# A change to a kernel

A Trainium2 kernel in raw Bass. Each change is traced through the code before it is run; then its result is given, and at the end why.

## The inputs

The reference program's inputs, by name, type and shape:

~~~text
x: float32 [8, 128, 128]
ctx_1024: float32 [8, 128, 128]
mask_Bx1xSxS2_if1: int32 [8, 1, 128, 128]
mask_BxSx1_ff1: float32 [8, 128, 1]
L0_xattn_Wv: float32 [128, 128]
L0_xattn_bv: float32 [128]
L0_xattn_Wk: float32 [128, 128]
L0_xattn_bk: float32 [128]
L0_xattn_Wq: float32 [128, 128]
L0_xattn_bq: float32 [128]
L0_xattn_Wo: float32 [128, 128]
L0_xattn_bo: float32 [128]
L0_xattn_rel_emb: float32 [128, 128]
L0_ffn_clip_x: float32 [1]
L0_ffn_clip_down: float32 [1]
L0_ffn_w_gate: float32 [352, 128]
L0_ffn_w_up: float32 [352, 128]
L0_ffn_w_down: float32 [128, 352]
L1_xattn_wq_w: float32 [128, 128]
L1_xattn_wq_b: float32 [128]
L1_xattn_wk_w: float32 [128, 128]
L1_xattn_wk_b: float32 [128]
L1_xattn_wv_w: float32 [128, 128]
L1_xattn_wv_b: float32 [128]
L1_xattn_wo_w: float32 [128, 128]
L1_xattn_wo_b: float32 [128]
L1_ffn_wqkv: float32 [2, 128, 1536]
L1_ffn_q_scale: float32 [2, 64]
L1_ffn_k_scale: float32 [2, 64]
L1_ffn_wo: float32 [2, 512, 128]
L1_ffn_ln_g: float32 [2, 128]
L1_ffn_ln_b: float32 [2, 128]
L1_ffn_w1: float32 [2, 128, 682]
L1_ffn_b1: float32 [2, 682]
L1_ffn_w2: float32 [2, 341, 128]
L1_ffn_b2: float32 [2, 128]
~~~

## The kernel

This version passes the check below. Parts that the changes do not touch are left out, as marked.

~~~python
from contextlib import ExitStack
import numpy as np
import concourse.bass as bass
from concourse import mybir
F32 = mybir.dt.float32
BF16 = mybir.dt.bfloat16
I32 = mybir.dt.int32
I8 = mybir.dt.int8
ALU = mybir.AluOpType
ACT = mybir.ActivationFunctionType
AX = mybir.AxisListType
P = 128
NB = 8
T = NB * P
H, D = 16, 8
G, HG = 2, 8
LH, LD = 8, 64
FT0 = (128, 128, 96)
I0 = sum(FT0)
FT1 = (128, 128, 85)
HID = sum(FT1)
QC = 8
NCH = P // QC
RING = 4
BANKS = 6
LAG = 4
EPS = 1e-5
MASKED = -float(2 ** 66)
BANDED = -float(2 ** 100)
QMAX = 127.0
SOFT = 1.0 / float(np.sqrt(np.float32(D)))
C_IDENT, C_SHIFT, C_BAND, C_ROWMASK, C_ROT, C_BANDX, C_END = 0, 128, 256, 384, 392, 648, 648 + 128
A_WQ, A_WK, A_WV, A_WO, A_BV, A_BO, A_BQK, A_REL, A_AM, A_END = 0, 256, 512, 640, 768, 896, 1024, 1028, 1028 + 512, 1548
B_WQ, B_WK, B_WV, B_WO, B_BV, B_BO, B_BQK, B_END = 0, 128, 256, 384, 512, 640, 768, 770
Q_WG, Q_WU, Q_WD, Q_CLIP, Q_END = 0, 384, 768, 1120, 1122
# ... lines 36 to 46 left out
def second_attention_pack(wq, wk, wv, wo, bq, bk, bv, bo):
    row = lambda b: np.broadcast_to(b, (P, P))
    return np.ascontiguousarray(np.concatenate([wq, wk, wv, wo, row(bv), row(bo), bq[:, None], bk[:, None]], 1))
# ... lines 50 to 69 left out
def build(nc, x_d, ctxT_d, maskT_d, const_d, l0_d, ffn0_d, l1_d, f_d, out_d):
    with ExitStack() as stack:
        def sb(name, shape, dt=F32):
            return stack.enter_context(nc.sbuf_tensor(name, [P, *shape], dt))
        sems = {}
        def sem(name):
            if name not in sems:
                sems[name] = stack.enter_context(nc.semaphore(name))
            return sems[name]
        X = sb("X", [NB, P])
        zv = sb("zv", [D + 1 + 2 * NB * H * (D + 1)])
        Y = sb("Y", [NB, P])
        ctxT = sb("ctxT", [T])
        YT = sb("YT", [T])
# ... lines 84 to 100 left out
        RSIZE = RING * 2 * NB * QC * HG
# ... lines 102 to 108 left out
        PT = sb("PT", [HG * NB * P])
        mneg = sb("mneg", [4, 4], BF16)
        O = sb("O", [NB, P])
        OT = sb("OT", [NB, P])
# ... lines 113 to 151 left out
        def view(base, at, *shape):
            size = int(np.prod(shape))
            names = "abcd"[:len(shape)]
            v = base[:, at:at + size]
            return v if len(shape) == 1 else v.rearrange(f"p ({' '.join(names)}) -> p {' '.join(names)}",
                                                         **dict(zip(names, shape)))
        Z = view(zv[:, :], 0, NB, P)
        VP0 = zv[:, :]
        ps = stack.enter_context(nc.psum_tensor("ps", [P, 8, 512], F32))
# ... lines 161 to 170 left out
        HG_ = view(big, 4096, 3, T)
        gelu = view(big, 7168, 4, 256)
        blkf = blk[:, :, :, :, :].rearrange("p a b c d -> p (a b c d)").bitcast(F32)
        OA = full[:, 3, :].rearrange("p (j c) -> p j c", j=2)
        OU = full[:, 3, 0:512].rearrange("p (j c) -> p j c", j=2)
        PA = (view(blkf, 4096, HG, NB, P), view(big, 0, HG, NB, P))
        VPAD = view(blkf, 0, D + 1 + 2 * NB * H * (D + 1))
        kblk = view(blkf, 4096, HG, NB, P)
        R = view(blkf, 0, 2, T)
        SQ = view(blkf, 4096, T)
        T2 = view(blkf, 5120, T)
        QT = view(blkf, 6144, 2, 4, P)
        KT = view(blkf, 7168, 2, 4, P)
        VL = view(blkf, 9216, 3, LH, LD)
        LOT = full[:, 0, 0:512].rearrange("p (a b) -> p a b", a=4)
        hT = full[:, 1, :].rearrange("p (n t) -> p n t", n=NB)
        def one_query_twice(c):
            g, q = c // NCH, (c % NCH) * QC
            src = (part, part1)[g][:, :, :].rearrange("p b (n t o) -> p (b n) t o", n=NB, o=1)
            return src[:, :, q:q + QC, :].to_broadcast([P, 2 * NB, QC, 2])
# ... lines 191 to 215 left out
        def _(pe):
            mm, tr = nc.tensor.matmul, nc.tensor.transpose
            def add(out, l, r, start=False):
                return mm(out, l, r, start=start, stop=False, skip_group_check=True)
            def transpose_norm(k, lo=0, hi=NB):
                for n in range(lo, hi):
                    pe.wait_ge(sem("y"), NB * k + n + 1)
                    i = tr(ps[:, 6 + n // 4, (n % 4) * P:(n % 4 + 1) * P], Y[:, n, :], ident)
                    if n % 4 == 3:
                        i.then_inc(sem("yT_ps"), 1)
            def project(wx, w, src, g, which):
                for c in range(2):
                    i = mm(ps[:, 2 * which + c, :], wx[:, w + P * g:w + P * (g + 1)],
                           src[:, 512 * c:512 * (c + 1)], start=True, stop=True)
                i.then_inc(sem("proj_ps"), 1)
            def second_keys(c):
                i = mm(ps[:, c, :], w_x1[:, B_WK:B_WK + P], ctxT[:, 512 * c:512 * (c + 1)], start=True, stop=True)
                if c == 1:
                    i.then_inc(sem("proj_ps"), 1)
            def values(c, bank, w):
                for n in range(4 * c, 4 * c + 4):
                    i = mm(ps[:, bank, (n % 4) * P:(n % 4 + 1) * P], ctxT[:, P * n:P * (n + 1)],
                           w, start=(n % 4 == 0), stop=True, skip_group_check=True)
                i.then_inc(sem("v_ps"), 1)
            def turn_first_o(h):
                pe.wait_ge(sem("o_norm"), 3 + h)
                for n in range(4 * h, 4 * h + 4):
                    i = tr(ps[:, h, (n % 4) * P:(n % 4 + 1) * P], O[:, n, :], ident)
                i.then_inc(sem("oT_ps"), 1)
            def project_first_o(h):
                pe.wait_ge(sem("oT"), 1 + h)
                for n in range(4 * h, 4 * h + 4):
                    i = mm(ps[:, 2 + h, (n % 4) * P:(n % 4 + 1) * P], OT[:, n, :], w_x[:, A_WO:A_WO + P],
                           start=(n % 4 == 0), stop=True, skip_group_check=True)
                i.then_inc(sem("wo_ps"), 1)
            def turn_second_o(h):
                pe.wait_ge(sem("o_norm"), 8 + 4 * h)
                if h == 1:
                    pe.wait_ge(sem("zT"), 1)
                for n in range(4 * h, 4 * h + 4):
                    i = tr(ps[:, 7, (n % 4) * P:(n % 4 + 1) * P], O[:, n, :], ident)
                i.then_inc(sem("oT_ps"), 1)
            def project_second_o(h):
                pe.wait_ge(sem("oT"), 3 + h)
                for n in range(4 * h, 4 * h + 4):
                    i = mm(ps[:, 7, (n % 4) * P:(n % 4 + 1) * P], OT[:, n, :], w_x1[:, B_WO:B_WO + P],
                           start=(n % 4 == 0), stop=True, skip_group_check=True)
                i.then_inc(sem("wo_ps"), 1)
# ... lines 264 to 300 left out
            def turn_last_chunk(c):
                pe.wait_ge(sem("st_copied"), c + 1)
                pe.wait_ge(sem("expd"), c - 4)
                for j in range(4):
                    i = tr(last_turned[:, P * j:P * (j + 1)], St_b[:, c % 4, P * j:P * (j + 1)], ident_b[:, :])
                i.then_inc(sem("last_turned"), 1)
            def shift_chunk(c):
                pe.wait_ge(sem("chunk_max"), c + 1)
                for j in range(4):
                    i = add(ps[:, c % BANKS, P * j:P * (j + 1)],
                            mneg[:, c % 4, j:j + 1].to_broadcast([P, P]), negid_b[:, :])
                i.then_inc(sem("shifted"), 1)
# ... lines 313 to 327 left out
            def turn_outputs_back(g, c):
                pe.wait_ge(sem("oa_taken"), 2 * g + c + 1)
                for k in range(4):
                    i = tr(ps[:, 6 + c, P * k:P * (k + 1)], OA[:, c, P * k:P * (k + 1)], ident)
                i.then_inc(sem("oa_back"), 1)
# ... lines 333 to 373 left out
            def unread(n, bank):
                for k in range(n):
                    mm(ps[:, bank, :], ident_b[:, :], rel3[:, 0, :, :].rearrange("p g c -> p (g c)"), start=True, stop=True)
            def spread_max(k):
                pe.wait_ge(sem("pmax"), k + 1)
                mm(ps[:, 5, 0:P], pmax[:, k:k + 1].to_broadcast([P, P]), ident, start=True, stop=True).then_inc(sem("spread"), 1)
# ... lines 380 to 414 left out
            def turn_rows1(h):
                for n in range(4 * h, 4 * h + 4):
                    pe.wait_ge(sem("y"), 2 * NB + n + 1)
                    i = tr(ps[:, 6 + h, (n % 4) * P:(n % 4 + 1) * P], Y[:, n, :], ident)
                i.then_inc(sem("yT_ps"), 1)
            def queries1(h):
                pe.wait_ge(sem("yT"), 5 + h)
                mm(ps[:, (4, 7)[h], :], w_x1[:, B_WQ:B_WQ + P], YT[:, 512 * h:512 * (h + 1)], start=True, stop=True)\
                    .then_inc(sem("proj_ps"), 1)
# ... lines 424 to 438 left out
            def turn1(u):
                pe.wait_ge(sem("exp1"), u + 1)
                for c in range(2):
                    if u >= 1:
                        pe.wait_ge(sem("pt1"), 2 * (u - 1) + c + 1)
                    for j in range(4):
                        i = tr(ps[:, 4 + c, P * j:P * (j + 1)], S1[:, u % 2, P * (4 * c + j):P * (4 * c + j + 1)], ident)
                    i.then_inc(sem("turned1"), 1)
# ... lines 447 to 470 left out
            def turn_first_z():
                pe.wait_ge(sem("res_added"), 5)
                for n in range(4):
                    pe.wait_ge(sem("z_in"), n + 1)
                    i = tr(ps[:, 7, n * P:(n + 1) * P], Z[:, n, :], ident)
                i.then_inc(sem("zT_ps"), 1)
            def turn_second_z():
                pe.wait_ge(sem("lexp"), 4)
                for n in range(4, NB):
                    pe.wait_ge(sem("z_in"), n + 1)
                    i = tr(ps[:, 4, (n % 4) * P:(n % 4 + 1) * P], Z[:, n, :], ident)
                i.then_inc(sem("zT_ps"), 1)
            def turn_next_z(i, q):
                j = q % 4
                pe.wait_ge(sem("z_down"), q + 1)
                pe.wait_ge(sem("lexp"), 2 * i + 2)
                for n in range(2):
                    t = tr(ps[:, 4, P * n:P * (n + 1)], Z[:, 2 * j + n, :], ident)
                t.then_inc(sem("zT_ps"), 1)
# ... lines 490 to 516 left out
            def score_band(i):
                if i >= 1:
                    pe.wait_ge(sem("lexp"), 2 * i)
                for c in range(2):
                    for s in range(2):
                        d, r = 64 * s, 64 * ((s + c) % 2)
                        add(ps[d:d + 64, 3 + c, :], ident_b[r:r + 64, r:r + 64],
                            band_b[r:r + 64, c, :].rearrange("p (o k) -> p o k", o=1).to_broadcast([64, 4, P]), start=True)
            def score(i):
                score_band(i)
                score_heads(i)
            def score_heads(i):
                pe.wait_ge(sem("kT"), i + 1)
                for h in range(LH):
                    d, j = 64 * (h % 2), h // 2
                    m = add(ps[:, 3 + h % 2, P * j:P * (j + 1)], QT[d:d + 64, i % 2, j, :], KT[d:d + 64, i % 2, j, :])
                m.then_inc(sem("lscores"), 1)
# ... lines 534 to 543 left out
            def turn_p_half(i, c):
                if i + 1 < 2 * NB:
                    pe.wait_ge(sem("kT"), i + 2)
                pe.wait_ge(sem("p_norm"), 2 * i + c + 1)
                for j in range(4):
                    t = tr(ps[:, 5 + c, P * j:P * (j + 1)], S1[:, i % 2, P * (4 * c + j):P * (4 * c + j + 1)], ident)
                t.then_inc(sem("pT_ps"), 1)
            def turn_p(i):
                turn_p_half(i, 0)
                turn_p_half(i, 1)
# ... lines 554 to 562 left out
            def shift_tokens(i, q):
                j = q % 4
                pe.wait_ge(sem("z"), 2 * q + 2)
                pe.wait_ge(sem("lexp"), 2 * i + 1 if i < 2 * NB else 4 * NB)
                if i >= 2 * NB:
                    pe.wait_ge(sem("yT"), 6 + q)
                mm(ps[:, 3, 0:P].rearrange("p (n e) -> p n e", n=2), const[:, C_SHIFT:C_SHIFT + P],
                   Z[:, 2 * j:2 * j + 2, 64:128], start=True, stop=True).then_inc(sem("shift_ps"), 1)
            def turn_norm(i, q):
                j = q % 4
                pe.wait_ge(sem("lexp"), 2 * i + 1 if i < 2 * NB else 4 * NB)
                for n in range(2):
                    pe.wait_ge(sem("y"), 3 * NB + 2 * q + n + 1)
                    t = tr(ps[:, 3, P * n:P * (n + 1)], Y[:, 2 * j + n, :], ident)
                t.then_inc(sem("yT_ps"), 1)
            def hidden_third(q, t, first):
                l, j = divmod(q, 4)
                r = FT1[t]
                for m in range(2):
                    x = mm(ps[0:r, first + t, 256 * m:256 * (m + 1)],
                           w_f[:, l, F_W1 + HID * m + P * t:F_W1 + HID * m + P * t + r],
                           YT[:, 256 * j:256 * (j + 1)], start=(m == 0), stop=True, skip_group_check=True)
                x.then_inc(sem("w1_ps"), 1)
            def hidden_wait(i, q):
                pe.wait_ge(sem("yT"), 7 + q)
                pe.wait_ge(sem("rotated"), min(i + 3, 2 * NB))
                pe.wait_ge(sem("qkv_read"), min(i + 3, 2 * NB))
                if hidden_done[0]:
                    pe.wait_ge(sem("ghid"), 3 * hidden_done[0])
                hidden_done[0] += 1
            def last_hidden():
                pe.wait_ge(sem("yT"), 14)
                pe.wait_ge(sem("loT"), 2 * NB)
                for t in range(3):
                    hidden_third(7, t, 4)
# ... lines 598 to 606 left out
            def down(i, q):
                l, j = divmod(q, 4)
                pe.wait_ge(sem("ghid"), 3 * q + 3)
                pe.wait_ge(sem("z"), min(i - 1, 2 * NB))
                if i > 2 * NB:
                    pe.wait_ge(sem("result"), q - 4)
# ... lines 613 to 681 left out
                    pe.wait_ge(sem("halves"), 1)
# ... lines 683 to 698 left out
                    pe.wait_ge(sem("halves"), q + 2)
# ... lines 700 to 708 left out
            def quarter_hidden_tile(i):
# ... lines 710 to 717 left out
                pe.wait_ge(sem("yT"), 7 + q)
                pe.wait_ge(sem("qkv_read"), min(i + 3, 2 * NB))
                if hidden_done[0]:
                    pe.wait_ge(sem("ghid"), 3 * hidden_done[0])
# ... lines 722 to 739 left out
            pe.wait_ge(sem("halves"), 7)
# ... lines 741 to 747 left out
            pe.wait_ge(sem("halves"), 8)
# ... lines 749 to 754 left out
        def _(dve):
            v = nc.vector
            done = [0]
            def step(i):
                i.then_inc(sem("dve_steps"), 1)
                done[0] += 1
            def settle():
                dve.wait_ge(sem("dve_steps"), done[0])
            def norm(k, src, dst, name, lo=0, hi=NB):
                moments(k, src, lo, hi)
                normalise(k, src, dst, name, lo, hi)
            step(v.memset(mv[:, :, 2:3], EPS))
            settle()
            def moments(k, src, lo, hi):
                for n in range(lo, hi):
                    step(v.bn_stats(stats[:, n, :], src[:, n, :]))
                settle()
                for n in range(lo, hi):
                    step(v.bn_aggr(mv[:, n, 0:2], stats[:, n, :]))
                settle()
                v.tensor_reduce(ve[:, lo:hi], mv[:, lo:hi, 1:3], AX.X, ALU.add).then_inc(sem("ln_var"), 1)
            def normalise(k, src, dst, name, lo, hi):
                dve.wait_ge(sem("ln_var"), k + 1)
                dve.wait_ge(sem("ln_root"), k + 1)
                newton(ve[:, lo:hi], r0[:, lo:hi], nt[:, :, lo:hi], rstd[:, lo:hi])
                for n in range(lo, hi):
                    v.tensor_scalar(dst[:, n, :], src[:, n, :], mv[:, n, 0:1], rstd[:, n:n + 1],
                                    ALU.subtract, ALU.mult).then_inc(sem(name), 1)
# ... lines 783 to 855 left out
            def add_projection(a, c):
                dve.wait_ge(sem("bias_added"), a + 1)
                dve.wait_ge(sem("wo_ps"), 2 * a + c + 1)
                x = X[:, 4 * c:4 * c + 4, :]
                v.tensor_tensor(x, ps[:, (2 + c, 7)[a], :].rearrange("p (n e) -> p n e", n=4), x, ALU.add)\
                    .then_inc(sem("res_added"), 1)
                dve.wait_ge(sem("res_added"), 4 * a + c + 1)
            def quantise(src, inv, tmp, out, name):
                step(v.tensor_scalar(tmp, src, inv, None, ALU.mult))
                settle()
                v.tensor_copy(out, tmp).then_inc(sem(name), 1)
# ... lines 867 to 950 left out
                    split_query_step(c - 2)
                if c in (6, 8, 10):
                    settle()
                    split_key_step((c - 6) // 2)
                if c == NCH + 1:
                    dve.wait_ge(sem("clip_exp"), 1)
                    step(v.tensor_scalar(sig[:, :], clipe[:, :], 1.0, None, ALU.add))
                    settle()
                    step(v.reciprocal(sig[:, :], sig[:, :]))
                if c in (18, 19, 20, 21, 22, 24, 25):
                    quantise_weight((18, 19, 20, 21, 22, 24, 25).index(c))
            divide(0, 1)
            divide(1, 0)
            divide(1, 1)
            add_projection(0, 0)
            moments(1, X, 0, 4)
            add_projection(0, 1)
            normalise(1, X, Y, "y", 0, 4)
            def largest_row(c):
                dve.wait_ge(sem("y"), NB + 4 * c + 4)
                step(v.tensor_reduce(ymax[:, c:c + 1], Y[:, 4 * c:4 * c + 4, :], AX.XY, ALU.max, apply_absolute_value=True))
            moments(2, X, 4, NB)
            largest_row(0)
            normalise(2, X, Y, "y", 4, NB)
            largest_row(1)
            settle()
            v.tensor_tensor(pmax[:, 0:1], ymax[:, 0:1], ymax[:, 1:2], ALU.max).then_inc(sem("pmax"), 1)
            def activation_scale(k):
                dve.wait_ge(sem("spread"), k + 1)
                step(v.tensor_reduce(gmax[:, k:k + 1], ps[:, 5, 0:P], AX.X, ALU.max))
                settle()
                step(v.tensor_scalar(asc[:, k:k + 1], gmax[:, k:k + 1], sig[:, k:k + 1], 1.0 / QMAX, ALU.mult, ALU.mult))
                settle()
                step(v.reciprocal(ainv[:, k:k + 1], asc[:, k:k + 1]))
                settle()
            activation_scale(0)
            for c in range(2):
                dve.wait_ge(sem("yT"), 3 + c)
                v.tensor_scalar(int8[:, c, :], YT[:, 512 * c:512 * (c + 1)], ainv[:, 0:1], None, ALU.mult).then_inc(sem("x_int8"), 1)
            dve.wait_ge(sem("x_int8"), 2)
            v.tensor_copy(xq[:, 512:1024], int8[:, 1, :]).then_inc(sem("xq_last"), 1)
            v.tensor_scalar(gusc[:, :], wsc[:, 0:6], asc[:, 0:1], None, ALU.mult).then_inc(sem("gu_scale"), 1)
            dve.wait_ge(sem("gu_scale"), 1)
            for u in range(6):
                c, t, r = u // 3, u % 3, FT0[u % 3]
                h = HID0[0:r, t, 512 * c:512 * (c + 1)]
                dve.wait_ge(sem("silu"), u + 1)
                v.scalar_tensor_tensor(h, ps[0:r, 2 * (u % 2) + 1, :], gusc[0:r, 3 + t:4 + t], silu[0:r, u % 2, :],
                                       ALU.mult, ALU.mult).then_inc(sem("hid"), 1)
                dve.wait_ge(sem("hid"), u + 1)
                step(v.tensor_reduce(hmax[0:r, u:u + 1], h, AX.X, ALU.max, apply_absolute_value=True))
            settle()
            v.tensor_reduce(pmax[:, 1:2], hmax[:, :], AX.X, ALU.max).then_inc(sem("pmax"), 1)
            activation_scale(1)
            for c in range(2):
                for t, r in enumerate(FT0):
                    v.tensor_scalar(int8[0:r, 3 * c + t, :], HID0[0:r, t, 512 * c:512 * (c + 1)], ainv[0:r, 1:2], None, ALU.mult)\
                        .then_inc(sem("h_int8"), 1)
                if c == 0:
                    dve.wait_ge(sem("h_int8"), 3)
                    v.tensor_copy(hq[0:r, 2, 0:512], int8[0:r, 2, :]).then_inc(sem("hq_last"), 1)
            def add_feed_forward(c):
                dve.wait_ge(sem("down_ps"), c + 1)
                t = St[:, c, :].rearrange("p (n e) -> p n e", n=4)
                x = X[:, 4 * c:4 * c + 4, :]
                step(v.scalar_tensor_tensor(t, ps[:, 6 + c, :].rearrange("p (n e) -> p n e", n=4), asc[:, 1:2],
                                            sdrow[:, :].rearrange("p (o e) -> p o e", o=1).to_broadcast([P, 4, P]),
                                            ALU.mult, ALU.mult))
                settle()
                v.tensor_tensor(x, t, x, ALU.add).then_inc(sem("res_added"), 1)
                dve.wait_ge(sem("res_added"), 3 + c)
            dve.wait_ge(sem("rows_ones"), 1)
            add_feed_forward(0)
            moments(3, X, 0, 4)
            take_values(1, 0)
            normalise(3, X, Y, "y", 0, 4)
            add_feed_forward(1)
            moments(4, X, 4, NB)
            take_values(1, 1)
            dve.wait_ge(sem("ln_var"), 5)
            dve.wait_ge(sem("ln_root"), 5)
            newton(ve[:, 4:NB], r0[:, 4:NB], nt[:, :, 4:NB], rstd[:, 4:NB], "rows_scaled")
            def divide_batch(n):
                dve.wait_ge(sem("o_back"), n + 1)
                o = ps[:, 7, 0:2 * P].rearrange("p (x c) -> p x c", c=32)[:, :, 0:2 * (D + 1)]                    .rearrange("p x (k c) -> p x k c", k=2)
                r = rec[:, 2 * (n % 2):2 * (n % 2) + 2, :].rearrange("p x (j k) -> p (x j) k", k=2)
                step(v.reciprocal(r, o[:, :, :, D]))
                settle()
                v.tensor_tensor(O[:, n, :].rearrange("p (k x d) -> p x k d", k=2, d=D), o[:, :, :, 0:D],
                                r.rearrange("p x (k o) -> p x k o", o=1).to_broadcast([P, H // 2, 2, D]),
                                ALU.mult).then_inc(sem("o_norm"), 1)
            for u in range(G * NB):
                s = ps[:, 2 * (u % 2):2 * (u % 2) + 2, :].rearrange("p b (h k) -> p (b h) k", k=P)
                dve.wait_ge(sem("scores1"), u + 1)
                step(v.tensor_reduce(m1[:, u % 2, :], s, AX.X, ALU.max))
                if u == 12:
                    add_projection(1, 0)
                    moments(5, X, 0, 4)
                settle()
                if u >= 2:
                    dve.wait_ge(sem("turned1"), 2 * (u - 1))
                v.tensor_tensor(S1[:, u % 2, :].rearrange("p (h k) -> p h k", h=HG), s,
                                m1[:, u % 2, :].rearrange("p (h o) -> p h o", o=1).to_broadcast([P, HG, P]),
                                ALU.subtract).then_inc(sem("less_max"), 1)
                if u in (5, 7, 9):
                    divide_batch((u - 5) // 2)
                elif u == 10:
                    divide_batch(3)
                elif u == 12:
                    normalise(5, X, Z, "z_in", 0, 4)
            heads = lambda t: t.rearrange("p (s h j) -> p s h j", s=2, h=LH)
            def rotate(i):
                l = i // NB
                dve.wait_ge(sem("squared"), i + 1)
                u = ps[:, 0:2, :].rearrange("p s (h j) -> p s h j", h=LH)
                tab = tabs[:, l, :, :, :].rearrange("p c s (o j) -> p c s o j", o=1)
                if i == 0:
                    dve.wait_ge(sem("tables"), 1)
                if i >= 2:
                    dve.wait_ge(sem("qkT_ps"), i - 1)
                if i >= 1:
                    dve.wait_ge(sem("pair_sum"), i)
                step(v.tensor_tensor(heads(R[:, i % 2, :]), u, tab[:, 0].to_broadcast([P, 2, LH, LD]), ALU.mult))
                t2 = heads(T2)
                step(v.tensor_tensor(t2[:, :, :, 0:32], u[:, :, :, 32:64],
                                     tab[:, 1, :, :, 0:32].to_broadcast([P, 2, LH, 32]), ALU.mult))
                v.tensor_tensor(t2[:, :, :, 32:64], u[:, :, :, 0:32],
                                tab[:, 1, :, :, 32:64].to_broadcast([P, 2, LH, 32]), ALU.mult)\
                    .then_inc(sem("rotated"), 1)
            def sum_squares(i):
                dve.wait_ge(sem("squared"), i + 1)
                step(v.tensor_reduce(ss_floor[:, :, 0], SQ.rearrange("p (h j) -> p h j", j=LD), AX.X, ALU.add))
                settle()
                v.tensor_reduce(ss[:, :], ss_floor[:, :, :], AX.X, ALU.max).then_inc(sem("ss"), 1)
            def unit_norm(i):
                dve.wait_ge(sem("root"), i + 1)
                dve.wait_ge(sem("pair_sum"), i + 1)
                newton(ss[:, :], lr0[:, :], lnt, lr[:, :])
                r = R[:, i % 2, :].rearrange("p (h j) -> p h j", j=LD)
                v.tensor_tensor(r, r, lr[:, :].rearrange("p (h o) -> p h o", o=1).to_broadcast([P, 2 * LH, LD]),
                                ALU.mult).then_inc(sem("rope"), 1)
            def largest(i):
                dve.wait_ge(sem("lscores"), i + 1)
                if i >= 2:
                    dve.wait_ge(sem("lexp"), 2 * (i - 1))
                v.tensor_reduce(lneg[:, i % 2, :], ps[:, 3:5, :].rearrange("p b (h k) -> p (b h) k", k=P),
                                AX.X, ALU.max, negate=True).then_inc(sem("lmax"), 1)
            def add_output(i):
                n = i % NB
                dve.wait_ge(sem("lwo_ps"), i + 1)
                if i >= NB:
                    dve.wait_ge(sem("z_down"), n // 2 + 1)
                v.tensor_tensor(Z[:, n, :], ps[:, 7, 0:P], Z[:, n, :], ALU.add).then_inc(sem("z"), 1)
            def normalise_p(i, c):
                dve.wait_ge(sem("lexp"), 2 * i + c + 1)
                r = lrec[:, 4 * c:4 * c + 4]
                step(v.reciprocal(r, lsum[:, i % 2, 4 * c:4 * c + 4]))
                settle()
                p = S1[:, i % 2, 512 * c:512 * (c + 1)].rearrange("p (h k) -> p h k", h=4)
                v.tensor_tensor(p, p, r.rearrange("p (h o) -> p h o", o=1).to_broadcast([P, 4, P]), ALU.mult)\
                    .then_inc(sem("p_norm"), 1)
            def gate_third(q, t):
                l, j = divmod(q, 4)
                r = FT1[t]
                dve.wait_ge(sem("gelu"), 3 * q + t + 1)
                v.scalar_tensor_tensor(HG_[0:r, t, 256 * j:256 * (j + 1)], ps[0:r, t + 4 * (q == 7), 0:256],
                                       w_f[0:r, l, F_B1 + t:F_B1 + t + 1], gelu[0:r, (3 * q + t) % 4, :],
                                       ALU.add, ALU.mult).then_inc(sem("ghid"), 1)
            def gate(q):
                for t in range(3):
                    gate_third(q, t)
            def add_down(q):
                j = q % 4
                dve.wait_ge(sem("z_bias"), q + 1)
                dve.wait_ge(sem("w2_ps"), q + 1)
                z = Z[:, 2 * j:2 * j + 2, :]
                v.tensor_tensor(z, ps[:, 7, 0:256].rearrange("p (n e) -> p n e", n=2), z, ALU.add)\
                    .then_inc(sem("z_down") if q < 4 else sem("result"), 1)
            def quarter_moments(q):
                dve.wait_ge(sem("halves"), q + 1)
                moments(7 + q, O, 2 * (q % 4), 2 * (q % 4) + 2)
            def quarter_rows(q):
                normalise(7 + q, O, Y, "y", 2 * (q % 4), 2 * (q % 4) + 2)
            rotate(0)
            sum_squares(0)
            divide_batch(4)
            unit_norm(0)
            divide_batch(5)
            rotate(1)
            sum_squares(1)
            largest(0)
            divide_batch(6)
            unit_norm(1)
            for i in range(4):
                if i >= 1:
                    largest(i)
                if i == 0:
                    divide_batch(7)
                if i >= 1:
                    unit_norm(i + 1)
                if i == 1:
                    normalise(6, X, Z, "z_in", 4, NB)
                normalise_p(i, 0)
                normalise_p(i, 1)
                rotate(i + 2)
                sum_squares(i + 2)
                if i == 0:
                    add_projection(1, 1)
                    moments(6, X, 4, NB)
                if i >= 1:
                    add_output(i - 1)
                if i == 3:
                    quarter_moments(0)
            for i in range(4, 2 * NB, 2):
                largest(i)
                unit_norm(i + 1)
                quarter_rows((i - 4) // 2)
                if i + 2 < 2 * NB:
                    rotate(i + 2)
                normalise_p(i, 0)
                normalise_p(i, 1)
                if i + 2 < 2 * NB:
                    sum_squares(i + 2)
                add_output(i - 1)
                if i + 2 == 2 * NB:
                    break
                i, q = i + 1, (i - 4) // 2
                for t in range(3):
                    gate_third(q, t)
                largest(i)
                unit_norm(i + 1)
                normalise_p(i, 0)
                normalise_p(i, 1)
                add_down(q)
                rotate(i + 2)
                quarter_moments(q + 1)
                sum_squares(i + 2)
                add_output(i - 1)
            largest(2 * NB - 1)
            normalise_p(2 * NB - 1, 0)
            normalise_p(2 * NB - 1, 1)
            quarter_moments(6)
            add_output(2 * NB - 2)
            quarter_rows(6)
            add_output(2 * NB - 1)
            gate(5)
            quarter_moments(7)
            quarter_rows(7)
            add_down(5)
            gate(6)
            gate(7)
            add_down(6)
            add_down(7)
        @block.scalar
        def _(act):
            a = nc.scalar.activation
            done = [0]
            def step(i):
                i.then_inc(sem("act_steps"), 1)
                done[0] += 1
            def settle():
                act.wait_ge(sem("act_steps"), done[0])
            def root(x, tmp, out, name):
                step(a(tmp, x, ACT.Ln))
                settle()
                a(out, tmp, ACT.Exp, scale=-0.5).then_inc(sem(name), 1)
            def norm_root(k):
                if k == 0:
                    lo, hi = 0, NB
                elif k < 7:
                    lo, hi = 4 - 4 * (k % 2), 8 - 4 * (k % 2)
                else:
                    lo, hi = 2 * ((k - 7) % 4), 2 * ((k - 7) % 4) + 2
                act.wait_ge(sem("ln_var"), k + 1)
                root(ve[:, lo:hi], lnv[:, lo:hi], r0[:, lo:hi], "ln_root")
            def take_projection(k, w, slot, bank, bias, first=None):
                act.wait_ge(sem("proj_ps"), k + 1)
                src = ps[:, bank:bank + 2, :].rearrange("p b c -> p (b c)")
                if first is not None:
                    step(a(first, src, ACT.Identity, bias=w[:, bias:bias + 1]))
                a(full[:, slot, :], src, ACT.Identity, bias=w[:, bias:bias + 1]).then_inc(sem("proj"), 1)
            def take_norm(k, c, scale=1.0, bias=0.0):
                act.wait_ge(sem("yT_ps"), 2 * k + c + 1)
                a(YT[:, 512 * c:512 * (c + 1)], ps[:, 6 + c, :], ACT.Identity, bias=bias, scale=scale)\
                    .then_inc(sem("yT"), 1)
            def take_output(k, c):
                act.wait_ge(sem("oT_ps"), 2 * k + c + 1)
                a(OT[:, 4 * c:4 * c + 4, :], ps[:, (c, 7)[k], :].rearrange("p (n e) -> p n e", n=4), ACT.Copy)\
                    .then_inc(sem("oT"), 1)
            roots = "natural_log_exp_and_others"
            nc.scalar.preload_act_table_set(roots)
            norm_root(0)
            act.wait_ge(sem("l0_in"), 16)
            act.wait_ge(sem("rel_cast"), 1)
            a(relX[0:64], relU[0:64], ACT.Copy).then_inc(sem("lower"), 1)
            act.wait_ge(sem("proj_ps"), 1)
            a(stU[:, 0, :], ps[:, 0:2, :].rearrange("p b c -> p (b c)"), ACT.Identity,
              bias=w_x[:, A_BQK + 2:A_BQK + 3]).then_inc(sem("proj"), 1)
            take_norm(0, 0)
            take_norm(0, 1)
            act.wait_ge(sem("proj_ps"), 2)
            a(high_b, ps[:, 2:4, :].rearrange("p b c -> p (b c)"), ACT.Identity,
              bias=w_x[:, A_BQK:A_BQK + 1]).then_inc(sem("proj"), 1)
            act.wait_ge(sem("proj"), 2)
            a(part[64:128, 1, :], high_b[64:128, :], ACT.Copy).then_inc(sem("query_high"), 1)
            a(stX[0:64, 0, :], stU[0:64, 0, :], ACT.Copy).then_inc(sem("lower"), 1)
            take_projection(2, w_x, 1, 4, A_BQK + 3, stU[:, 1, :])
            take_projection(3, w_x, 3, 2, A_BQK + 1)
            def take_outputs(g, c):
                act.wait_ge(sem("o_ps"), 2 * g + c + 1)
                a(OA[:, c, :], ps[:, 6 + c, :], ACT.Copy).then_inc(sem("oa_taken"), 1)
            def set_pairs(c):
                if c == NCH:
                    act.wait_ge(sem("query_split"), 2)
                if c >= RING:
                    act.wait_ge(sem("ring"), c - RING + 1)
                a(pairs[:, c % RING], one_query_twice(c), ACT.Copy).then_inc(sem("pairs"), 1)
            act.wait_ge(sem("query_high"), 1)
            act.wait_ge(sem("ring"), 1)
            set_pairs(RING - 1)
            for i in range(G * NCH + LAG):
                if i == 8:
                    act.wait_ge(sem("ffn0_in"), 16)
                    a(clipe[:, :], w_f0[:, Q_CLIP:Q_CLIP + 2], ACT.Exp, scale=-1.0).then_inc(sem("clip_exp"), 1)
                if i < G * NCH:
                    act.wait_ge(sem("scores"), i + 1)
                    if i >= 4:
                        act.wait_ge(sem(f"chunk_back{i % 4}"), 16 * (i // 4))
                    a(St_b[:, i % 4, :], ps[:, i % BANKS, :], ACT.Copy).then_inc(sem("st_copied"), 1)
                if i == 1:
                    act.wait_ge(sem("proj"), 4)
                    a(high_b, full[:, 3, :], ACT.Copy).then_inc(sem("query_cast"), 1)
                if i == 2:
                    a(stX[0:64, 1, :], stU[0:64, 1, :], ACT.Copy).then_inc(sem("lower"), 1)
                if i == 6:
                    act.wait_ge(sem("query_low"), 1)
                    a(part1[0:64, 0, :], high_b[0:64, :], ACT.Copy).then_inc(sem("query_split"), 1)
                if i == 7:
                    a(part1[64:128, 1, :], high_b[64:128, :], ACT.Copy).then_inc(sem("query_split"), 1)
                if i + RING < G * NCH:
                    set_pairs(i + RING)
                if i >= LAG:
                    c, q = i - LAG, (i - LAG) % NCH * QC
                    act.wait_ge(sem("shifted"), c + 1)
                    a(PA[c // NCH][:, :, :, q:q + QC], ps[:, c % BANKS, :].rearrange("p (n q h) -> p h n q", q=QC, n=NB),
                      ACT.Exp, scale=SOFT).then_inc(sem("expd"), 1)
                if i == 25:
                    take_outputs(0, 0)
            take_outputs(0, 1)
            take_outputs(1, 0)
            take_outputs(1, 1)
            take_output(0, 0)
            take_output(0, 1)
            act.wait_ge(sem("wqT_ps"), 1)
            for m in range(2):
                a(wqT[:, m, :], ps[:, 4, 192 * m:192 * m + I0 // 2].bitcast(BF16), ACT.Copy).then_inc(sem("wqT"), 1)
            norm_root(1)
            act.wait_ge(sem("wqT_ps"), 2)
            for t, r in enumerate(FT0):
                a(wdT[0:r, t, :], ps[0:r, 5, 64 * t:64 * (t + 1)].bitcast(BF16), ACT.Copy).then_inc(sem("wqT"), 1)
            a(sdrow[:, :], ps[:, 5, 192:192 + P], ACT.Copy).then_inc(sem("wqT"), 1)
# ... lines 1312 to 1327 left out
                for t, r in enumerate(FT0[0:2 + c]):
                    act.wait_ge(sem("h_int8"), 3 * c + t + 1)
                    a(hq[0:r, t, 512 * c:512 * (c + 1)], int8[0:r, 3 * c + t, :], ACT.Copy).then_inc(sem("hq"), 1)
            def take_rows1(c):
                act.wait_ge(sem("yT_ps"), 5 + c)
                a(YT[:, 512 * c:512 * (c + 1)], ps[:, 6 + c, :], ACT.Identity, bias=0.0, scale=1.0).then_inc(sem("yT"), 1)
            def take_queries1(c):
                act.wait_ge(sem("proj_ps"), 6 + c)
                a(full[:, 2, 512 * c:512 * (c + 1)], ps[:, (4, 7)[c], :], ACT.Identity, bias=w_x1[:, B_BQK:B_BQK + 1])\
                    .then_inc(sem("proj"), 1)
            norm_root(3)
            take_rows1(0)
            take_queries1(0)
            norm_root(4)
            def take_turned_z(h):
                act.wait_ge(sem("zT_ps"), h + 1)
                z = ps[:, (7, 4)[h], :].rearrange("p (n t) -> p n t", n=4)
                step(a(hT[0:64, 4 * h:4 * h + 4, :], z[0:64], ACT.Copy))
                a(hT[64:128, 4 * h:4 * h + 4, 1:P], z[64:128, :, 0:P - 1], ACT.Copy).then_inc(sem("zT"), 1)
            def take_next_z(q):
                j = q % 4
                act.wait_ge(sem("zT_ps"), 3 + q)
                z = ps[:, 4, 0:256].rearrange("p (n t) -> p n t", n=2)
                step(a(hT[0:64, 2 * j:2 * j + 2, :], z[0:64], ACT.Copy))
                a(hT[64:128, 2 * j:2 * j + 2, 1:P], z[64:128, :, 0:P - 1], ACT.Copy).then_inc(sem("zT"), 1)
            def square(i):
                act.wait_ge(sem("qk_ps"), i + 1)
                if i >= 1:
                    act.wait_ge(sem("ss"), i)
                a(SQ, ps[:, 0:2, :].rearrange("p b c -> p (b c)"), ACT.Square).then_inc(sem("squared"), 1)
            def take_v(i):
                act.wait_ge(sem("v_tile_ps"), i + 1)
                if i >= 3:
                    act.wait_ge(sem("lo_ps"), i - 2)
                a(VL[:, i % 3, :, 0:LD], ps[:, 2, :].rearrange("p (h d) -> p h d", h=LH), ACT.Copy)\
                    .then_inc(sem("qkv_read"), 1)
            def head_root(i):
                act.wait_ge(sem("ss"), i + 1)
                root(ss[:, :], lss[:, :], lr0[:, :], "root")
            def take_turned_o(i):
                act.wait_ge(sem("lo_ps"), i + 1)
                if i >= 1:
                    act.wait_ge(sem("lwo_ps"), i)
                a(LOT, ps[:, 5, :].rearrange("p (j t) -> p j t", j=4), ACT.Copy).then_inc(sem("loT"), 1)
            def take_turned_qk(i):
                act.wait_ge(sem("qkT_ps"), i + 1)
                if i >= 2:
                    act.wait_ge(sem("lscores"), i - 1)
                step(a(QT[:, i % 2, :, :], ps[:, 5, :].rearrange("p (j t) -> p j t", j=4), ACT.Copy))
                a(KT[:, i % 2, :, :], ps[:, 6, :].rearrange("p (j k) -> p j k", j=4), ACT.Copy).then_inc(sem("kT"), 1)
            def exponential_half(i, c):
                act.wait_ge(sem("lmax"), i + 1)
                if i >= 2:
                    act.wait_ge(sem("pT_ps"), 2 * (i - 1))
                for j in range(4):
                    k = 4 * c + j
                    e = a(S1[:, i % 2, P * k:P * (k + 1)], ps[:, 3 + c, P * j:P * (j + 1)], ACT.Exp,
                          bias=lneg[:, i % 2, k:k + 1], accum_out=lsum[:, i % 2, k:k + 1])
                e.then_inc(sem("lexp"), 1)
            def exponential(i):
                exponential_half(i, 0)
                exponential_half(i, 1)
            def take_turned_half(i, c):
                act.wait_ge(sem("pT_ps"), 2 * i + c + 1)
                if i >= 2:
                    act.wait_ge(sem("lo_ps"), i - 1)
                a(P1[:, i % 2, 512 * c:512 * (c + 1)], ps[:, 5 + c, :], ACT.Copy).then_inc(sem("p_turned"), 1)
            def take_turned_p(i):
                take_turned_half(i, 0)
                take_turned_half(i, 1)
            def take_lower_half(q):
                j = q % 4
                act.wait_ge(sem("z"), 2 * q + 2)
                step(a(O[:, 2 * j:2 * j + 2, 0:64], Z[:, 2 * j:2 * j + 2, 0:64], ACT.Copy))
            def take_shifted_half(q):
                j = q % 4
                settle()
                act.wait_ge(sem("shift_ps"), q + 1)
                a(O[:, 2 * j:2 * j + 2, 64:128], ps[:, 3, 0:P].rearrange("p (n e) -> p n e", n=2), ACT.Copy)\
                    .then_inc(sem("halves"), 1)
            def take_quarter_norm(q):
                l, j = divmod(q, 4)
                act.wait_ge(sem("yT_ps"), 7 + q)
                a(YT[:, 256 * j:256 * (j + 1)], ps[:, 3, 0:256], ACT.Identity, bias=w_f[:, l, F_LN + 1:F_LN + 2],
                  scale=w_f[:, l, F_LN:F_LN + 1]).then_inc(sem("yT"), 1)
            def take_gelu_third(q, t):
                l, r, u = q // 4, FT1[t], 3 * q + t
                act.wait_ge(sem("w1_ps"), 3 * q + ((2, 3, 1)[t] if q < 6 else t + 1))
                if u >= 4:
                    act.wait_ge(sem("ghid"), u - 3)
                a(gelu[0:r, u % 4, :], ps[0:r, t + 4 * (q == 7), 256:512], ACT.Gelu,
                  bias=w_f[0:r, l, F_B1 + 3 + t:F_B1 + 4 + t]).then_inc(sem("gelu"), 1)
            def take_gelu(q):
                for t in range(3):
                    take_gelu_third(q, t)
            def take_batch(n):
                act.wait_ge(sem("weighed1"), 2 * n + 2)
                if n >= 2:
                    act.wait_ge(sem("o_back"), n - 1)
                a(OU[:, n % 2, :], ps[:, 6, 0:2 * P], ACT.Copy).then_inc(sem("o_taken"), 1)
            U = G * NB
            for u in range(U + 1):
                if u >= 1:
                    w = u - 1
                    for c in range(2):
                        act.wait_ge(sem("turned1"), 2 * w + c + 1)
                        if w >= 2:
                            act.wait_ge(sem("weighed1"), w - 1)
                        a(P1[:, w % 2, 512 * c:512 * (c + 1)], ps[:, 4 + c, :], ACT.Copy).then_inc(sem("pt1"), 1)
                if u == 11:
                    take_output(1, 0)
                if u == 12:
                    norm_root(5)
                if u == 14:
                    act.wait_ge(sem("h_zeroed"), 1)
                    take_turned_z(0)
                if u == 15:
                    act.wait_ge(sem("scores1"), G * NB)
                    square(0)
                if u < U:
                    act.wait_ge(sem("less_max"), u + 1)
                    a(S1[:, u % 2, :], S1[:, u % 2, :], ACT.Exp, scale=SOFT).then_inc(sem("exp1"), 1)
                if u == 1:
                    take_rows1(1)
                if u == 3:
                    take_queries1(1)
                if u >= 3 and u % 2 == 1:
                    take_batch((u - 3) // 2)
                if u == 16:
                    take_v(0)
            head_root(0)
            square(1)
            take_v(1)
            take_batch(7)
            take_turned_qk(0)
            head_root(1)
            for i in range(4):
                if i >= 1:
                    take_turned_o(i - 1)
                if i == 1:
                    norm_root(6)
                exponential(i)
                square(i + 2)
                take_turned_qk(i + 1)
                if i == 0:
                    take_output(1, 1)
                if i == 1:
                    take_turned_z(1)
                if i == 3:
                    take_lower_half(0)
                    take_shifted_half(0)
                take_v(i + 2)
                take_turned_p(i)
                head_root(i + 2)
                if i == 3:
                    norm_root(7)
            for i in range(4, 2 * NB, 2):
                q, more = (i - 4) // 2, i + 2 < 2 * NB
                take_turned_o(i - 1)
                exponential_half(i, 0)
                if more:
                    square(i + 2)
                    take_v(i + 2)
                take_quarter_norm(q)
                exponential_half(i, 1)
                take_turned_qk(i + 1)
                if not more:
                    break
                nc.scalar.preload_act_table(ACT.Gelu)
                take_turned_half(i, 0)
                take_gelu_third(q, 0)
                take_turned_half(i, 1)
                take_gelu_third(q, 1)
                take_gelu_third(q, 2)
                nc.scalar.preload_act_table_set(roots)
                head_root(i + 2)
                i = i + 1
                exponential(i)
                square(i + 2)
                take_turned_o(i - 1)
                take_lower_half(q + 1)
                take_shifted_half(q + 1)
                if q < 4:
                    take_next_z(q)
                take_turned_qk(i + 1)
                take_v(i + 2)
                take_turned_p(i)
                norm_root(8 + q)
                head_root(i + 2)
            take_turned_p(2 * NB - 2)
            exponential_half(2 * NB - 1, 0)
            take_turned_o(2 * NB - 2)
            exponential_half(2 * NB - 1, 1)
            take_lower_half(6)
            take_shifted_half(6)
            take_turned_p(2 * NB - 1)
            norm_root(13)
            take_turned_o(2 * NB - 1)
            nc.scalar.preload_act_table(ACT.Gelu)
            take_gelu(5)
            take_quarter_norm(6)
            take_lower_half(7)
            take_shifted_half(7)
            nc.scalar.preload_act_table_set(roots)
            norm_root(14)
            nc.scalar.preload_act_table(ACT.Gelu)
            take_quarter_norm(7)
            take_gelu(6)
            take_gelu(7)
        @block.gpsimd
        def _(pool):
            g_ = nc.gpsimd
            row = lambda t: t.rearrange("p (o e) -> p o e", o=1).to_broadcast([P, NB, P])
            g_.memset(VP0, 0.0).then_inc(sem("values_zeroed"), 1)
            pool.wait_ge(sem("values_zeroed"), 1)
            g_.memset(VP0[:, D + 1:].rearrange("p (r c) -> p r c", c=2 * (D + 1))[:, :, D:D + 1], 1.0)\
                .then_inc(sem("value_ones"), 1)
            def add_bias(k, bo, y):
                pool.wait_ge(sem("y"), y)
                g_.tensor_tensor(X[:, :, :], X[:, :, :], row(bo), ALU.add).then_inc(sem("bias_added"), 1)
            pool.wait_ge(sem("l0_in"), 16)
            pool.wait_ge(sem("scores"), NCH + 2)
            add_bias(0, w_x[:, A_BO:A_BO + P], NB)
            pool.wait_ge(sem("expd"), G * NCH)
            g_.memset(VPAD, 0.0).then_inc(sem("rows_zeroed"), 1)
            pool.wait_ge(sem("rows_zeroed"), 1)
            g_.memset(VPAD[:, D + 1:].rearrange("p (r c) -> p r c", c=2 * (D + 1))[:, :, D:D + 1], 1.0)\
                .then_inc(sem("rows_ones"), 1)
            pool.wait_ge(sem("proj"), 5)
            pool.wait_ge(sem("gu_scale"), 1)
            for h in range(HG):
                g_.tensor_scalar(kblk[:, h, :, :], full[:, 0, :].rearrange("p (n t) -> p n t", n=NB),
                                 const[:, C_ROWMASK + h:C_ROWMASK + h + 1], 1.0, ALU.mult, ALU.mult)\
                    .then_inc(sem("key_blocks"), 1)
            pool.wait_ge(sem("rows_scaled"), 1)
            for n in range(4, NB):
                g_.tensor_scalar(Y[:, n, :], X[:, n, :], mv[:, n, 0:1], rstd[:, n:n + 1], ALU.subtract, ALU.mult)\
                    .then_inc(sem("y"), 1)
            pool.wait_ge(sem("l1_in"), 16)
            add_bias(1, w_x1[:, B_BO:B_BO + P], 3 * NB)
            pool.wait_ge(sem("bias_added"), 2)
            g_.memset(hT[64:128, :, 0:1], 0.0).then_inc(sem("h_zeroed"), 1)
            pool.wait_ge(sem("h_zeroed"), 1)
            pool.wait_ge(sem("f_in"), 32)
            pool.wait_ge(sem("const_in"), 16)
            rot = const[:, C_ROT:C_ROT + 256].rearrange("p (s c j) -> p c s j", s=2, c=2)
            for l in range(2):
                sc = w_f[:, l, F_SC:F_SC + P].rearrange("p (s j) -> p s j", s=2)
                g_.tensor_tensor(tabs[:, l, 0, :, :], rot[:, 0], sc, ALU.mult).then_inc(sem("pool_steps"), 1)
                for k in (0, 32):
                    i = g_.tensor_tensor(tabs[:, l, 1, :, k:k + 32], rot[:, 1, :, k:k + 32], sc[:, :, 32 - k:64 - k], ALU.mult)
                    i.then_inc(sem("tables") if l == 1 and k == 32 else sem("pool_steps"), 1)
            bias_row = lambda t: t.rearrange("p (o e) -> p o e", o=1).to_broadcast([P, 2, P])
            def sum_pairs(i):
                pool.wait_ge(sem("rotated"), i + 1)
                if i >= 6 and i % 2 == 0:
                    pool.wait_ge(sem("p_norm"), 2 * (i - 2) + 2)
                g_.tensor_tensor(R[:, i % 2, :], R[:, i % 2, :], T2, ALU.add).then_inc(sem("pair_sum"), 1)
            for i in range(4):
                sum_pairs(i)
            for q in range(8):
                for i in range(4 + 2 * q, min(6 + 2 * q, 2 * NB)):
                    sum_pairs(i)
                l, j = divmod(q, 4)
                z, x = Z[:, 2 * j:2 * j + 2, :], X[:, 2 * j:2 * j + 2, :]
                pool.wait_ge(sem("halves"), q + 1)
                i = g_.tensor_tensor(z, z, bias_row(w_f[:, l, F_B2:F_B2 + P]), ALU.add)
                if l == 1:
                    i.then_inc(sem("z_bias1"), 1)
                    pool.wait_ge(sem("z_bias1"), j + 1)
                    i = g_.tensor_tensor(z, z, x, ALU.add)
                i.then_inc(sem("z_bias"), 1)
def kernel(**inputs):
    import concourse.bacc as bacc
    from concourse.bass_utils import run_bass_kernel_spmd
    i = {k: np.asarray(v) for k, v in inputs.items()}
    c = np.ascontiguousarray
    l0 = cross_attention_pack(
        *(i["L0_xattn_" + k] for k in ("Wq", "Wk", "Wv", "Wo", "bq", "bk", "bv", "bo", "rel_emb")),
        am=i["mask_BxSx1_ff1"][:, :, 0].T)
    l1 = second_attention_pack(
        *(i[f"L1_xattn_w{k}_w"].T for k in "qkvo"), *(i[f"L1_xattn_w{k}_b"] for k in "qkvo"))
    tiles = lambda w, n: np.pad(w, ((0, P * n - w.shape[0]), (0, 0))).reshape(n, P, -1).transpose(1, 0, 2).reshape(P, -1)
    ffn0 = c(np.concatenate([tiles(i["L0_ffn_w_gate"], 3), tiles(i["L0_ffn_w_up"], 3), i["L0_ffn_w_down"],
                             np.broadcast_to(np.stack([i["L0_ffn_clip_x"][0], i["L0_ffn_clip_down"][0]]), (P, 2))], 1))
    f = []
    for l in range(2):
        p = {k: i["L1_ffn_" + k][l] for k in ("wqkv", "q_scale", "k_scale", "wo", "ln_g", "ln_b", "w1", "b1", "w2", "b2")}
        f.append(np.concatenate([
            p["wqkv"], tiles(p["wo"], 4), p["w1"], tiles(p["w2"], 3),
            tiles(p["b1"][:HID, None], 3), tiles(p["b1"][HID:, None], 3), np.broadcast_to(p["b2"], (P, P)),
            p["ln_g"][:, None], p["ln_b"][:, None],
            np.broadcast_to(np.concatenate([p["q_scale"], p["k_scale"]]), (P, P))], 1))
    arrays = {
        "x": c(i["x"].transpose(1, 0, 2)), "ctxT": c(i["ctx_1024"].transpose(2, 0, 1).reshape(P, T)),
        "maskT": c(i["mask_Bx1xSxS2_if1"][:, 0].transpose(2, 0, 1).reshape(P, T)),
        "const": constants(), "l0": l0, "ffn0": ffn0, "l1": l1, "f": c(np.stack(f)),
    }
    nc = bacc.Bacc("TRN2", target_bir_lowering=False, num_devices=1)
    args = [nc.dram_tensor(f"{k}_dram", a.shape, mybir.dt.from_np(a.dtype), kind="ExternalInput").ap()
            for k, a in arrays.items()]
    out = nc.dram_tensor("out_dram", (P, NB, P), F32, kind="ExternalOutput").ap()
    build(nc, *args, out)
    r = run_bass_kernel_spmd(nc, [{f"{k}_dram": a for k, a in arrays.items()}], core_ids=[0])
    return c(np.asarray(r.results[0]["out_dram"]).transpose(1, 0, 2))
~~~

## The check

Each version is built for the chip and then run in the instruction-level simulator with its race detector on. The run must end, and the outputs must be finite and agree with the reference within bounds. A version can fail by a data race, a semaphore race, a deadlock, NaN or inf, wrong values, a read of memory that it has not written, or a refusal by the build. The simulator fills memory that was never written with NaN and refuses most reads of bytes that still belong to an earlier tile.

## Change 1, to the kernel above

~~~diff
--- before.py
+++ after.py
@@ -1128,6 +1128,8 @@
                     .then_inc(sem("z_down") if q < 4 else sem("result"), 1)
             def quarter_moments(q):
                 dve.wait_ge(sem("halves"), q + 1)
+                if 1 <= q <= 5:
+                    dve.wait_ge(sem("low_half"), q)
                 moments(7 + q, O, 2 * (q % 4), 2 * (q % 4) + 2)
             def quarter_rows(q):
                 normalise(7 + q, O, Y, "y", 2 * (q % 4), 2 * (q % 4) + 2)
@@ -1505,7 +1507,6 @@
                 exponential(i)
                 square(i + 2)
                 take_turned_o(i - 1)
-                take_lower_half(q + 1)
                 take_shifted_half(q + 1)
                 if q < 4:
                     take_next_z(q)
@@ -1583,11 +1584,18 @@
                 if i >= 6 and i % 2 == 0:
                     pool.wait_ge(sem("p_norm"), 2 * (i - 2) + 2)
                 g_.tensor_tensor(R[:, i % 2, :], R[:, i % 2, :], T2, ALU.add).then_inc(sem("pair_sum"), 1)
-            for i in range(4):
+            def take_lower_half(q):
+                j = q % 4
+                pool.wait_ge(sem("z"), 2 * q + 2)
+                g_.tensor_copy(O[:, 2 * j:2 * j + 2, 0:64], Z[:, 2 * j:2 * j + 2, 0:64]).then_inc(sem("low_half"), 1)
+            for i in range(6):
                 sum_pairs(i)
             for q in range(8):
-                for i in range(4 + 2 * q, min(6 + 2 * q, 2 * NB)):
-                    sum_pairs(i)
+                if 1 <= q <= 5:
+                    i = 2 + 2 * q
+                    sum_pairs(i + 2)
+                    take_lower_half(q)
+                    sum_pairs(i + 3)
                 l, j = divmod(q, 4)
                 z, x = Z[:, 2 * j:2 * j + 2, :], X[:, 2 * j:2 * j + 2, :]
                 pool.wait_ge(sem("halves"), q + 1)
~~~

### Trace

1. The diff, hunk by hunk.
 - DVE `quarter_moments(q)`: for q = 1..5 a new wait `low_half >= q` before `moments` reads O.
 - Act odd-tile body: `take_lower_half(q + 1)` is removed. It waited `z`, read Z columns 0:64, wrote O columns 0:64 and stepped `act_steps`.
 - Pool: a new `take_lower_half(q)` waits `z >= 2q+2`, copies Z to O with `g_.tensor_copy` and increments `low_half`. `sum_pairs` now runs 0..5 up front, and for q = 1..5 it runs as `sum_pairs(i+2)`, copy, `sum_pairs(i+3)` with i = 2+2q.

2. Are all quarters still copied exactly once? The Act loop takes i = 4, 6, 8, 10, 12 and breaks at 14, so q = 0..4 and the removed calls covered quarters 1..5. Act keeps quarters 0, 6 and 7. Pool copies 1..5. Nothing is missing or doubled.

3. Are all pair sums kept? Up front: 0..5. q=1: i=4, giving 6 and 7. q=3: i=8, giving 10 and 11. q=5: i=12, giving 14 and 15. At q=6 and 7 there are none. Before, `range(4+2q, min(6+2q, 16))` gave 4,5 at q=0 through 14,15 at q=5 and nothing afterwards. The sequence and its place relative to the bias adds are the same; only the copy is inserted. The later `i = g_.tensor_tensor(...)` rebinds `i` after its last use in that trip.

4. Legality. The copy is fp32, SBUF to SBUF, `[128, 2, 64]` on both sides; the Trainium skill bars GPSIMD only from PSUM, and none is touched. Sharing SBUF ports with DVE costs time and not order.

5. Is Z ready for the copy? Rows 2j and 2j+1 are written by `add_output(2q)` and `add_output(2q+1)`, and the latter raises `z` to 2q+2. For q=1: rows 2,3, `z >= 4`. For q=5: tiles 10 and 11, rows 2,3, `z >= 12`. DVE is the only printed writer of `z`, one increment per tile, so the count is unambiguous. Pool's own earlier bias add on rows 0:2 or 2:4 is ordered through `z_bias`, `add_down`, `z_down`, `add_output`, `z`.

6. Could Pool overwrite O while someone still reads it?
 - q=1..3: O held the second attention output, read by PE in `turn_second_o`. `add_projection(1, 1)` waits `wo_ps`, which PE raises after those transposes, and DVE does this at i=0, before the add that makes `z` 4. Matmuls complete in program order by the Trainium skill's TensorE page, so the read is over.
 - q=4: rows 0:2 are read by `quarter_moments(0)` and `quarter_rows(0)` on DVE at i=3 and i=4; `z >= 10` comes from `add_output(9)`, at i=10.
 - q=5: `quarter_rows(1)` runs at i=6, and `z >= 12` comes from `add_output(11)`. DVE is a strict FIFO queue, and `settle`s and waits of later steps lie between. Closed.

7. Does DVE see the new lower half? `low_half` is raised once per copy by Pool alone, first for q=1, so `low_half >= q` means copy q is done. `quarter_rows(q)` follows `quarter_moments(q)` on DVE. The upper half comes through `halves >= q+1`. Quarters 0, 6 and 7 keep Act's `step` plus `settle()` before the `halves` increment.

8. Did the removed Act wait on `z` protect something else? `take_shifted_half(q+1)` follows directly and writes O columns 64:128. It waits `shift_ps >= q+2`; PE's `shift_tokens` waits `z >= 2q+2` for its own quarter before the matmul. The order after DVE's old reads of O survives through PE. `settle()` now covers only earlier steps, and `done[0]` is counted as emitted, so it is attainable.

9. `halves` used to imply that Z's lower part had been read. Who used that? Pool's bias add writes Z after `halves >= q+1`. Now the reader is Pool itself, earlier on the same queue. Could the write overtake the copy? The GPSIMD page warns that cores are not ordered against each other, but both instructions touch the same partitions, and core k serves only partitions 16k..16k+15 of each and starts N+1 after finishing its share of N. No core writes what another core reads, and a whole `sum_pairs` and a wait stand between. The hazard is write after read, not read after write; DVE has a similar unguarded case in `rec` across `divide_batch(n)` and `divide_batch(n+2)`.
 DVE's later `add_down(q)` write waits `z_bias >= q+1`, behind the copy, and in layer 0 `add_output(8+n)` waits `z_down`.

10. PE waits on `halves` too, in partly omitted code (quarter_down_tile among it). What `halves` still proves, that the shifted PSUM in bank 3 was read, is unchanged; no printed PE line reads Z or O columns 0:64 on its strength.

11. Cross-engine rewrites of O. Act writes quarter 0 lower; Pool rewrites it at q=4: `halves`, DVE moments, then `z` link them. Pool writes quarters 2 and 3; Act rewrites at q=6, 7 after `z >= 14`, 16. DVE waited `low_half >= 2`, 3 long before those increments. Closed.

12. Deadlock, first trip, i=4. DVE: `unit_norm(5)` needs `pair_sum >= 6`, done up front; `rotate(6)`, `normalise_p(4)` gives `p_norm` 10, `add_output(3)` gives `z` 4. Pool: `sum_pairs(6)` needs `rotated >= 7` and `p_norm >= 10`; then the copy needs `z >= 4`; all precede tile 5 on DVE. Tile 5: `unit_norm(6)` needs `pair_sum >= 7`, met before the copy; `add_down(0)` needs `z_bias >= 1`, issued before `sum_pairs(6)`; `rotate(7)` frees `sum_pairs(7)`; `quarter_moments(1)` needs `low_half >= 1`, met by a copy that never needs tile 5.

13. Middle trip, i=8 (q=2 on DVE): `add_output(7)` gives `z` 8, copy 3 passes, and `quarter_moments(3)` at tile 9 waits `low_half >= 3`. Last trip, i=12: `add_output(11)` gives 12, copy 5 passes, `quarter_moments(5)` at tile 13 passes; `sum_pairs(15)` needs `rotate(15)`, earlier on DVE at tile 13. At i=14 `unit_norm(15)` needs `pair_sum >= 16`, which Pool reaches. No cycle. `add_output(i-1)` needs PE's `lwo_ps` for an older tile, whose pair sum precedes the copy. qkv and project_o are partly omitted but unchanged.

14. Weighing: no fault was found. The riskiest new access is Pool's copy reading Z next to Pool's bias add on the same rows, closed by same-core queue order; the O read is closed by `dve.wait_ge(sem("low_half"), q)`. Remaining doubt lies in omitted PE lines and the semaphore total. The forecast is a pass.

Verdict before the run: it passes the check (chance of passing: 88 in 100).

### Result

The version failed with a data race.

~~~text
RaceCondition: Single-core race (core 0)
WRITE(zv) without proper synchronization with prior op READ(zv) which is Pool instruction #39, but this WRITE is only synchronized with Pool instructions through #38.
Prior Instruction I-6782 :  PL TensorCopy wait:S[z]>=4 out=[dt.float32@O_set+256:[[1024, 128], [128, 2], [1, 64]]] in=[dt.float32@zv_set+256:[[2313, 128], [128, 2], [1, 64]]]  update:S[low_half]++1
Current Instruction I-6786 :  PL TensorTensor wait:S[halves]>=2 out=[dt.float32@zv_set+256:[[2313, 128], [1, 256]]] in=[dt.float32@zv_set+256:[[2313, 128], [1, 256]], dt.float32@w_f_set+3120:[[6756, 128], [0, 2], [1, 128]]] op=AluOpType.add  update:S[z_bias]++1
~~~

## Trying a fix

The prior read is Pool #39, the `TensorCopy` that waits `z` >= 4: `take_lower_half(1)`, reading columns 0:64 of Z rows 2 and 3. The current write waits `halves` >= 2: the q = 1 bias add over both rows, synchronized only through #38. The change moved the read to Pool but left the bias add with its old wait. Once, Act's `settle()` put that read before the `halves` increment; now Act never waits for the copy, and only DVE waits for `low_half`, after its own `halves` wait. Step 9 took queue order for completion; an intervening `sum_pairs(7)` supplies none. The same gap exists for q = 2..5. The bias add must wait for `low_half` >= q, the count after copy q. Waiting there leaves `sum_pairs(i + 3)` free.

~~~diff
--- before.py
+++ after.py
@@ -1600,4 +1600,6 @@
                 z, x = Z[:, 2 * j:2 * j + 2, :], X[:, 2 * j:2 * j + 2, :]
                 pool.wait_ge(sem("halves"), q + 1)
+                if 1 <= q <= 5:
+                    pool.wait_ge(sem("low_half"), q)
                 i = g_.tensor_tensor(z, z, bias_row(w_f[:, l, F_B2:F_B2 + P]), ALU.add)
                 if l == 1:
~~~

Copy q raises `low_half` to q after its read of Z, so the new wait orders every bias add for q = 1..5 behind it. The wait depends only on an earlier Pool instruction, so it closes no cycle, and the next increment follows it on Pool. No count changes. The later Z writes by DVE stay behind `z_bias`. What remains is a second race that this one hid, perhaps in left-out PE lines; a pass is likely. Chance of passing: 90 in 100.

The patched version passed the check.

The run confirms that one wait on `low_half` before the bias add removes the race and hides no second one; the patched version was not run on a chip. It cures the fault and keeps the whole change. It gives up only the freedom of the bias add to start before the copy has completed: `sum_pairs(i + 3)` stays ahead of the wait. The word "must" in the try is too strong: any semaphore path from the copy's completion to the bias add would order the pair, for example a wait on `low_half` by Act ahead of the `halves` increment. Only the wait shown was run.

## Why change 1 failed

To the race detector, a Pool write needs a semaphore path from Pool's own earlier read of the same bytes, or an explicit drain between the two; its report finds no path from the copy to the bias add. Before the change the read was Act's, and `settle()` ahead of the `halves` increment ordered it before the bias add. The intervening `sum_pairs(7)` cannot replace it: its `rotated` wait leads back through `rotate(7)` to `pair_sum >= 7`, which ends at `sum_pairs(6)`, before the copy.

A chip would likely be unharmed (not run). Both operands start at partition 0 and cover 128 partitions, so each core rewrites only what it read itself. The Trainium skill's GPSIMD page says a core starts the next instruction when its share of the last is finished.

The trace in hindsight. Step 9 went wrong. It found the exact pair and closed it with "Could the write overtake the copy? ... both instructions touch the same partitions". Per-core queue order is an argument about the chip, and it was taken for what the race detector accepts. Its comparison with `rec` on DVE was also wrong: that case is not unguarded, because `divide_batch(n+1)` issues a later `step` and its `settle()` waits for it before `divide_batch(n+2)` writes the slot again.

The printed code showed the gap: `low_half` had no waiter on Pool. In layer 1 the same loop already puts `pool.wait_ge(sem("z_bias1"), j + 1)` between two Pool operations on `z`.

Step 9 was right that `add_down(q)` is safe: `z_bias` is raised by a Pool instruction behind the copy, and for q = 1 to 5 DVE's earlier `low_half >= q` in `quarter_moments(q)` orders it as well. Step 14 repeated the queue-order claim for Pool's own write.

To carry over. When a read moves onto Pool, and Pool later overwrites the same bytes, look for an explicit drain between them or a wait on Pool that the increment of the read, or of a later Pool compute instruction, reaches directly or through other engines. The old cross-engine semaphore no longer vouches for that read, and Pool's program order does not satisfy the race detector.
